# Layer-3 epilogue moved to ScalarE with accumulator sums, and layer-3 quarter 2 split through PSUM between plain and vector-lowered chunks

A Trainium2 kernel in raw Bass, reviewed for correctness before it was run.

## The reference

~~~python
import numpy as np
import jax
import jax.numpy as jnp
def _softmax(x, axis=-1):
    return jax.nn.softmax(x, axis=axis)
def _gelu(x):
    return jax.nn.gelu(x, approximate=True)
def _silu(x):
    return jax.nn.silu(x)
def _sigmoid(x):
    return jax.nn.sigmoid(x)
def _layernorm(x, axis=-1, eps=1e-05):
    m = jnp.mean(x, axis=axis, keepdims=True)
    v = jnp.var(x, axis=axis, keepdims=True)
    return (x - m) / jnp.sqrt(v + eps)
def _scatter_add(tgt, idx, src, axis=0):
    return tgt.at[idx].add(src)
def _segment_sum(src, seg, n):
    return jax.ops.segment_sum(src, seg, n)
kernel_name = 'mk_rec_standalone_d1_rec_r8_745814'
def setup_inputs(seed: int=0):
    np.random.seed(seed)
    _w = jnp.asarray
    def _rec_inputs():
        import jax
        import jax.numpy as jnp
        _rk = jax.random.key(seed)
        r_x0 = -0.000292821 + 1.00034 * jax.random.normal(jax.random.fold_in(_rk, 1), (512, 32, 64), jnp.float32)
        return r_x0
    r_x0 = _rec_inputs()
    def _L0_rec_setup():
        import jax, jax.numpy as jnp
        import numpy as np
        B, M, D = (256, 32, 64)
        SIZES = (128, 128, 128)
        def _cin(x0, Ws, bs):
            h = x0
            outs = []
            n = len(Ws)
            for i in range(n):
                H = h.shape[1]
                Wk = Ws[i].reshape(Ws[i].shape[0], H, M)
                xk = jax.nn.relu(jnp.einsum('bhd,bmd,ohm->bod', h, x0, Wk) + bs[i][None, :, None])
                if i != n - 1:
                    half = xk.shape[1] // 2
                    outs.append(xk[:, :half])
                    h = xk[:, half:]
                else:
                    outs.append(xk)
            return jnp.concatenate([o.sum(axis=-1) for o in outs], axis=1)
        key = jax.random.key(seed)
        ks = jax.random.split(key, 7)
        x0 = jax.random.normal(ks[0], (B, M, D), dtype=jnp.float32)
        inp = {'x0': x0}
        prev = M
        for i, s in enumerate(SIZES):
            inp[f'W{i + 1}'] = jax.random.normal(ks[1 + 2 * i], (s, prev * M), dtype=jnp.float32) * 0.05
            inp[f'b{i + 1}'] = jnp.zeros((s,), dtype=jnp.float32)
            prev = s // 2 if i != len(SIZES) - 1 else s
        return inp
    _L0_rec_all = _L0_rec_setup()
    _L0_rec_in = {k: v for k, v in _L0_rec_all.items() if k in ('W1', 'b1', 'W2', 'b2', 'W3', 'b3')}
    del _L0_rec_all
    return {'r_x0': r_x0, 'L0_rec_W1': _L0_rec_in['W1'], 'L0_rec_b1': _L0_rec_in['b1'], 'L0_rec_W2': _L0_rec_in['W2'], 'L0_rec_b2': _L0_rec_in['b2'], 'L0_rec_W3': _L0_rec_in['W3'], 'L0_rec_b3': _L0_rec_in['b3']}
def reference(r_x0, L0_rec_W1, L0_rec_b1, L0_rec_W2, L0_rec_b2, L0_rec_W3, L0_rec_b3):
    import jax
    import jax.numpy as jnp
    def _L0_rec_ref(x0, W1, b1, W2, b2, W3, b3):
        import jax, jax.numpy as jnp
        import numpy as np
        B, M, D = (256, 32, 64)
        SIZES = (128, 128, 128)
        def _cin(x0, Ws, bs):
            h = x0
            outs = []
            n = len(Ws)
            for i in range(n):
                H = h.shape[1]
                Wk = Ws[i].reshape(Ws[i].shape[0], H, M)
                xk = jax.nn.relu(jnp.einsum('bhd,bmd,ohm->bod', h, x0, Wk) + bs[i][None, :, None])
                if i != n - 1:
                    half = xk.shape[1] // 2
                    outs.append(xk[:, :half])
                    h = xk[:, half:]
                else:
                    outs.append(xk)
            return jnp.concatenate([o.sum(axis=-1) for o in outs], axis=1)
        return _cin(x0, (W1, W2, W3), (b1, b2, b3))
    y = _L0_rec_ref(r_x0, L0_rec_W1, L0_rec_b1, L0_rec_W2, L0_rec_b2, L0_rec_W3, L0_rec_b3)
    return y
_drawn_inputs = setup_inputs
def setup_inputs(seed=0):
    import zlib
    import numpy as np
    out = dict(_drawn_inputs(seed))
    spreads = {'L0_rec_b1': (0.0, 0.34), 'L0_rec_b2': (0.0, 0.398), 'L0_rec_b3': (0.0, 0.358)}
    factors = {}
    for name, (base, spread) in spreads.items():
        noise = np.random.default_rng([zlib.crc32(name.encode()), seed]).standard_normal(out[name].shape)
        drawn = base * np.exp(spread * noise) if base else spread * noise
        out[name] = jnp.asarray(drawn.astype(out[name].dtype))
    for name, factor in factors.items():
        out[name] = (out[name] * factor).astype(out[name].dtype)
    return out
~~~

## The kernel before

This version passed the check below.

~~~python
import concourse.bass as bass
from concourse import mybir
from contextlib import ExitStack
import numpy as np
B, M, D = 512, 32, 64
HID, OUT = 64, 128
TOK = B * D
T = 512
BT = T // D
TILES = TOK // T
BLK = 32
NB = 128 // BLK
XC = M // NB
G = 4
ROWS = 128 + XC
Q = 4
MIXED = 2
PARTS = {1: 2, 2: 1}
HEADS = 2
WARM = 3, 2
HEAD = G + 1
FIRST = 2
XSLOTS, PSLOTS, HSLOTS, LSLOTS = 4, 4, 4, 3
BANKS = 2
BLOCKS = B // 128
def x_rows():
    n = np.arange(ROWS)
    return (n % BLK + XC * (n // BLK)) % M
def shift_rows():
    p = np.arange(128)[:, None]
    return p % BLK, x_rows()[p + np.arange(XC)[None, :]]
def live(t):
    return 0 <= t < TILES
def kind(i, layer, q):
    if layer == 0:
        return "plain" if i < HEADS else "pool"
    return ("vector", "pool", "mixed" if PARTS[layer] else "plain", "pool")[q]
def parts(i, layer, q):
    k = kind(i, layer, q)
    return slice(G, G) if k == "plain" else slice(G - PARTS[layer], G) if k == "mixed" else slice(0, G)
def chunk_order(layer):
    whole = [G * MIXED + c for c in range(G - PARTS[layer])]
    return [c for c in range(G * Q) if c not in whole] + whole
ORDER = {layer: chunk_order(layer) for layer in (1, 2)}
NP = {layer: G * (Q - 1) + PARTS[layer] for layer in (1, 2)}
def spread_by_act(t):
    return t == 0
GROUPS = [(i, layer, q) for i in range(TILES + 2) for layer in range(3) if live(i - layer)
          for q in range(Q if layer else 1)]
def numbered(*kinds):
    return {g: n for n, g in enumerate(g for g in GROUPS if kind(*g) in kinds)}
POOL_NO, VECTOR_NO, PLAIN_NO = numbered("pool", "mixed"), numbered("vector"), numbered("plain", "mixed")
SPLIT_NO, SLOT_NO = numbered("pool", "vector", "mixed"), numbered("pool", "plain", "mixed")
SPLITS, SLOTTED = list(SPLIT_NO), list(SLOT_NO)
LAYER_NO = {u: n for n, u in enumerate((i, layer) for i in range(TILES + 2) for layer in range(3) if live(i - layer))}
LAYERS = list(LAYER_NO)
USE_NO = {u: n for n, u in enumerate((i, layer, lay) for i in range(TILES + 2) for layer in range(3) if live(i - layer)
                                     for lay in range(2 if layer else 1))}
USES = list(USE_NO)
def cin_kernel(nc, xrows, xdup, w1, w1t, w2, w3, bias, ident_in, out):
    f32, f32r = mybir.dt.float32, mybir.dt.float32r
    ALU, ACT, AX = mybir.AluOpType, mybir.ActivationFunctionType, mybir.AxisListType
    ctx = ExitStack()
    with ctx:
        def sb(name, shape, dt=f32):
            return ctx.enter_context(nc.sbuf_tensor(name, shape, dt))
        def ps(name, shape):
            return ctx.enter_context(nc.psum_tensor(name, shape, f32))
        def sem(name):
            return ctx.enter_context(nc.semaphore(name))
        W5 = sb("W5", [128, OUT])
        W1H, W1L = sb("W1H", [128, G, OUT], f32r), sb("W1L", [128, G, OUT], f32r)
        WF = {n: sb(f"WF{n}", [128, G * Q - NP[n], OUT]) for n in (1, 2)}
        WH = {n: sb(f"WH{n}", [128, NP[n], OUT], f32r) for n in (1, 2)}
        WL = {n: sb(f"WL{n}", [128, NP[n], OUT], f32r) for n in (1, 2)}
        bias_sb = sb("bias_sb", [128, 3])
        ident = sb("ident", [128, 128])
        X = sb("X", [128, XSLOTS, XC, T])
        XD = sb("XD", [128, T])
        H = [sb("H2", [128, 2, T]), sb("H3", [128, 2, T])]
        ZN = sb("ZN", [128, T])
        ZS = sb("ZS", [128, PSLOTS, G, T])
        ZH = sb("ZH", [128, HSLOTS, G, T], f32r)
        ZL = sb("ZL", [128, LSLOTS, G, T], f32r)
        R12 = sb("R12", [128, T])
        R3 = sb("R3", [128, T])
        S12 = sb("S12", [128, B + BT])
        S3 = sb("S3", [128, B])
        W1 = X[:, 2, 0, :].rearrange("p (g o) -> p g o", g=G)
        W1T = X[:, 2, 1, :].rearrange("p (g o) -> p g o", g=G)
        staged = X[:, 3, :, :].rearrange("p j (g o) -> p (j g) o", g=G)
        WS = {1: staged[:, 0:NP[1], :], 2: staged[:, NP[1]:NP[1] + NP[2], :]}
        OUTS = X[:, 0, 0:2, :].rearrange("p a (b c) -> p (a b) c", b=2)
        ACC = [ps(f"ACC{n}", [128, T]) for n in range(BANKS)]
        HP = [ps(f"HP{n}", [128, T]) for n in range(BANKS)]
        ZP = ps("ZP", [128, G, T])
        TR = [ZP[:, n, :] for n in range(BLOCKS)]
        w1_loaded, w5_loaded = sem("w1_loaded"), sem("w5_loaded")
        ws_loaded = [sem("ws_loaded2"), sem("ws_loaded3")]
        wf_loaded = [sem("wf_loaded2"), sem("wf_loaded3")]
        bias_loaded, ident_loaded = sem("bias_loaded"), sem("ident_loaded")
        w1_summed, w1_high, w1_low = sem("w1_summed"), sem("w1_high"), sem("w1_low")
        w_high, w_low = sem("w_high"), sem("w_low")
        cleared, blank = sem("cleared"), sem("blank")
        x_rest, first_ready = sem("x_rest"), sem("first_ready")
        x_head = [sem(f"x_head{n}") for n in range(HEADS)]
        x_loaded = [sem(f"x_loaded{n}") for n in range(XSLOTS)]
        xd_loaded = sem("xd_loaded")
        lay1_loaded = [sem("lay1_loaded2"), sem("lay1_loaded3")]
        operand_copied = sem("operand_copied")
        narrow_ready, narrow_used = sem("narrow_ready"), sem("narrow_used")
        product_ready, vector_ready = sem("product_ready"), sem("vector_ready")
        plain_used = sem("plain_used")
        high_ready, high_used = sem("high_ready"), sem("high_used")
        low_by_pool, low_by_dve, low_used = sem("low_by_pool"), sem("low_by_dve"), sem("low_used")
        direct_done = [sem("direct_done2"), sem("direct_done3")]
        hidden_done = [sem("hidden_done2"), sem("hidden_done3")]
        relu_done = [sem(f"relu_done{n}") for n in range(3)]
        sums12, sums3 = sem("sums12"), sem("sums3")
        tr_done, tr12_done = sem("tr_done"), sem("tr12_done")
        outs_ready, out12_ready, stored = sem("outs_ready"), sem("out12_ready"), sem("stored")
        block = ctx.enter_context(nc.Block())
        def wait_low(engine, g):
            if kind(*g) == "vector":
                engine.wait_ge(low_by_dve, VECTOR_NO[g] + 1)
            else:
                engine.wait_ge(low_by_pool, POOL_NO[g] + 1)
        def wait_relu(engine, i, layer):
            engine.wait_ge(relu_done[layer], i - layer + 1)
        def spread_hidden(engine, t, layer):
            engine.wait_ge(hidden_done[layer], t + 1)
            lay0, lay1 = H[layer][:, 0, :], H[layer][:, 1, :]
            src = HID if layer == 0 else 0
            rows = lay0[src:src + HID, :]
            engine.dma_start(lay1[BLK:BLK + HID, :], rows).then_inc(lay1_loaded[layer], 16)
            engine.dma_start(lay1[0:BLK, :], rows[BLK:HID, :]).then_inc(lay1_loaded[layer], 16)
            engine.dma_start(lay1[128 - BLK:128, :], rows[0:BLK, :]).then_inc(lay1_loaded[layer], 16)
        @block.sync
        def _(sp):
            def load_x(t):
                src = bass.AP(xrows.tensor, t * ROWS * T, [[T, 128], [1, XC * T]])
                to = X[:, t % XSLOTS, :, :].rearrange("p j t -> p (j t)")
                sp.dma_start(to, src).then_inc(x_loaded[t % XSLOTS], 16)
            def load_x_part(t, first, end, landed):
                src = bass.AP(xrows.tensor, (t * ROWS + first) * T, [[T, 128], [1, (end - first) * T]])
                to = X[:, t, first:end, :].rearrange("p j t -> p (j t)")
                sp.dma_start(to, src).then_inc(landed, 16)
            def load_xd(t):
                if t >= 1:
                    sp.wait_ge(operand_copied, USE_NO[t - 1, 0, 0] + 1)
                sp.dma_start(XD[:, :], xdup[t, :, :]).then_inc(xd_loaded, 16)
            def load_weights(w, wd):
                n = NP[w + 1]
                sp.dma_start(WS[w + 1], wd[:, 0:n, :]).then_inc(ws_loaded[w], 16)
                sp.dma_start(WF[w + 1][:, :, :], wd[:, n:G * Q, :]).then_inc(wf_loaded[w], 16)
            load_xd(0)
            load_x_part(0, 0, FIRST, x_head[0])
            sp.dma_start(W1, w1[:, 0:G, :]).then_inc(w1_loaded, 16)
            sp.dma_start(W1T, w1t).then_inc(w1_loaded, 16)
            load_x_part(0, FIRST, HEAD, x_rest)
            sp.dma_start(W5[:, :], w1[:, G, :]).then_inc(w5_loaded, 16)
            sp.dma_start(bias_sb[:, :], bias).then_inc(bias_loaded, 16)
            load_xd(1)
            load_x_part(1, 0, HEAD, x_head[1])
            load_weights(0, w2)
            load_x_part(0, HEAD, XC, x_loaded[0])
            load_x_part(1, HEAD, XC, x_loaded[1])
            load_weights(1, w3)
            sp.dma_start(ident[:, :], ident_in).then_inc(ident_loaded, 16)
            for i in range(TILES + 2):
                t = i + 1
                if live(t) and t >= HEADS:
                    load_xd(t)
                    if t == 2:
                        sp.wait_ge(w1_low, 1)
                        sp.wait_ge(plain_used, HEADS)
                    if t == 3:
                        sp.wait_ge(w_low, 2)
                    if t >= XSLOTS:
                        sp.wait_ge(product_ready, SLOT_NO[t - XSLOTS + 2, 2, Q - 1] + 1)
                    load_x(t)
                if live(i) and not spread_by_act(i):
                    spread_hidden(sp, i, 0)
                if live(i - 1) and not spread_by_act(i - 1):
                    spread_hidden(sp, i - 1, 1)
            for n in range(BLOCKS - 1):
                sp.wait_ge(outs_ready, n + 1)
                sp.dma_start(out[128 * n:128 * n + 128, :], OUTS[:, n, :]).then_inc(stored, 16)
            last = BLOCKS - 1
            sp.wait_ge(out12_ready, 1)
            sp.dma_start(out[128 * last:B, 0:OUT], OUTS[:, last, 0:OUT]).then_inc(stored, 16)
            sp.wait_ge(outs_ready, BLOCKS)
            sp.dma_start(out[128 * last:B, OUT:2 * OUT], OUTS[:, last, OUT:2 * OUT]).then_inc(stored, 16)
            sp.wait_ge(stored, 16 * (BLOCKS + 1))
        @block.vector
        def _(dve):
            nc.vector.memset(S12[HID:2 * HID, 0:BT], 0.0).then_inc(cleared, 1)
            nc.vector.memset(S12[0:HID, B:B + BT], 0.0).then_inc(cleared, 1)
            def sum_w1():
                dve.wait_ge(w1_loaded, 32)
                w = W1[:, 1:G, :]
                nc.vector.tensor_tensor(w, w, W1T[:, 1:G, :], ALU.add).then_inc(w1_summed, 1)
            def low_w1():
                dve.wait_ge(w1_high, 1)
                nc.vector.tensor_tensor(W1L[:, :, :], W1, W1H[:, :, :], ALU.subtract).then_inc(w1_low, 1)
            def low_weights(w):
                dve.wait_ge(w_high, w + 1)
                nc.vector.tensor_tensor(WL[w + 1][:, :, :], WS[w + 1], WH[w + 1][:, :, :], ALU.subtract).then_inc(w_low, 1)
            def h_over(u, chunks):
                bank = HP[u % BANKS][:, :]
                p, c = bank.ap
                return bass.AP(bank.tensor, bank.offset, [list(p), [0, chunks], list(c)])
            def product(i, layer, q):
                g = i, layer, q
                t, u = i - layer, USE_NO[i, layer, q // 2]
                dve.wait_ge(operand_copied, u + 1)
                if layer == 0:
                    if i < HEADS:
                        dve.wait_ge(x_head[i], 16)
                    else:
                        dve.wait_ge(x_loaded[i % XSLOTS], 16 * (i // XSLOTS + 1))
                if layer == 1 and q == 1 and t < HEADS:
                    dve.wait_ge(x_loaded[t], 16)
                h = h_over(u, G)
                x = X[:, t % XSLOTS, G * (q % 2):G * (q % 2) + G, :]
                if kind(*g) == "vector":
                    if VECTOR_NO[g] >= 1:
                        dve.wait_ge(low_by_dve, VECTOR_NO[g])
                    nc.vector.tensor_tensor(ZP[:, :, :], h, x, ALU.mult).then_inc(vector_ready, 1)
                    return
                m = SLOT_NO[g]
                if g == (0, 0, 0):
                    c = slice(0, FIRST)
                    nc.vector.tensor_tensor(ZS[:, m, c, :], h_over(u, FIRST), x[:, c, :], ALU.mult).then_inc(first_ready, 1)
                    sum_w1()
                    dve.wait_ge(x_rest, 16)
                    c = slice(FIRST, G)
                    nc.vector.tensor_tensor(ZS[:, m, c, :], h_over(u, G - FIRST), x[:, c, :],
                                            ALU.mult).then_inc(product_ready, 1)
                    return
                if m >= PSLOTS:
                    before = SLOTTED[m - PSLOTS]
                    if kind(*before) != "pool":
                        dve.wait_ge(plain_used, PLAIN_NO[before] + 1)
                    if kind(*before) != "plain":
                        dve.wait_ge(low_by_pool, POOL_NO[before] + 1)
                nc.vector.tensor_tensor(ZS[:, m % PSLOTS, :, :], h, x, ALU.mult).then_inc(product_ready, 1)
            def narrow(i):
                u = USE_NO[i, 0, 0]
                if i >= 1:
                    dve.wait_ge(narrow_used, i)
                nc.vector.tensor_tensor(ZN[:, :], HP[u % BANKS][:, :], X[:, i % XSLOTS, G, :],
                                        ALU.mult).then_inc(narrow_ready, 1)
            def low(i, layer, q):
                n = SPLIT_NO[i, layer, q]
                if n >= LSLOTS:
                    dve.wait_ge(low_used, n - LSLOTS + 1)
                dve.wait_ge(high_ready, n + 1)
                nc.vector.tensor_tensor(ZL[:, n % LSLOTS, :, :], ZP[:, :, :], ZH[:, n % HSLOTS, :, :],
                                        ALU.subtract).then_inc(low_by_dve, 1)
            def sum12(i):
                lo, hi = (0 if live(i) else HID), (2 * HID if live(i - 1) else HID)
                if live(i):
                    dve.wait_ge(relu_done[0], i + 1)
                if live(i - 1):
                    dve.wait_ge(relu_done[1], i)
                nc.vector.reduce_sum(S12[lo:hi, BT * i:BT * i + BT],
                                     R12[lo:hi, :].rearrange("p (b d) -> p b d", d=D), AX.X).then_inc(sums12, 1)
            def sum3(t):
                dve.wait_ge(relu_done[2], t + 1)
                nc.vector.reduce_sum(S3[:, BT * t:BT * t + BT],
                                     R3[:, :].rearrange("p (b d) -> p b d", d=D), AX.X).then_inc(sums3, 1)
            def gather12(n):
                if n < BLOCKS - 1:
                    dve.wait_ge(tr_done, n + 1)
                else:
                    dve.wait_ge(tr12_done, BLOCKS)
                tr, o = TR[n], OUTS[:, n, :]
                nc.vector.tensor_copy(o[:, 0:HID], tr[:, 0:HID])
                last = nc.vector.tensor_copy(o[:, HID:2 * HID], tr[:, OUT + HID:2 * OUT])
                if n == BLOCKS - 1:
                    last.then_inc(out12_ready, 1)
            def gather3(n):
                dve.wait_ge(tr_done, n + 1)
                nc.vector.tensor_copy(OUTS[:, n, OUT:2 * OUT], TR[n][:, 2 * OUT:3 * OUT]).then_inc(outs_ready, 1)
            for i in range(TILES + 3):
                if live(i):
                    product(i, 0, 0)
                    narrow(i)
                if i == 2:
                    low_weights(1)
                if live(i - 1):
                    product(i, 1, 0)
                    if i == 1:
                        low_weights(0)
                        sum12(0)
                        low_w1()
                    product(i, 1, 1)
                    if i == 1:
                        low(i, 1, 0)
                    product(i, 1, 2)
                if 1 <= i - 1 <= TILES:
                    sum12(i - 1)
                if live(i - 1):
                    if i > 1:
                        low(i, 1, 0)
                    product(i, 1, 3)
                if live(i - 2):
                    product(i, 2, 0)
                    product(i, 2, 1)
                    if i == TILES + 1:
                        low(i, 2, 0)
                    product(i, 2, 2)
                    if live(i - 3):
                        sum3(i - 3)
                    if i <= TILES:
                        low(i, 2, 0)
                    product(i, 2, 3)
            for n in range(BLOCKS - 1):
                gather12(n)
                gather3(n)
            gather12(BLOCKS - 1)
            sum3(TILES - 1)
            gather3(BLOCKS - 1)
        @block.gpsimd
        def _(pool):
            nc.gpsimd.memset(R3[:, :], 0.0).then_inc(blank, 1)
            for g in POOL_NO:
                n, m = SPLIT_NO[g], SLOT_NO[g]
                if n >= LSLOTS:
                    pool.wait_ge(low_used, n - LSLOTS + 1)
                pool.wait_ge(high_ready, n + 1)
                c = parts(*g)
                nc.gpsimd.tensor_tensor(ZL[:, n % LSLOTS, c, :], ZS[:, m % PSLOTS, c, :], ZH[:, n % HSLOTS, c, :],
                                        ALU.subtract).then_inc(low_by_pool, 1)
        @block.scalar
        def _(act):
            def wait_use(u):
                i, layer, lay = USES[u]
                if layer == 0:
                    act.wait_ge(narrow_ready, i + 1)
                else:
                    act.wait_ge(product_ready, SLOT_NO[i, layer, 2 * lay + 1] + 1)
            def copy_operand(i, layer, lay):
                u, t = USE_NO[i, layer, lay], i - layer
                if layer == 0:
                    act.wait_ge(xd_loaded, 16 * (t + 1))
                    src = XD[:, :]
                else:
                    if lay == 0:
                        act.wait_ge(direct_done[layer - 1], t + 1)
                    else:
                        act.wait_ge(lay1_loaded[layer - 1], 48 * (t + 1))
                    src = H[layer - 1][:, lay, :]
                if u >= BANKS:
                    wait_use(u - BANKS)
                nc.scalar.activation(HP[u % BANKS][:, :], src, ACT.Copy).then_inc(operand_copied, 1)
            def high(i, layer, q):
                g = i, layer, q
                if kind(*g) == "plain":
                    return
                n = SPLIT_NO[g]
                if n >= HSLOTS:
                    act.wait_ge(high_used, n - HSLOTS + 1)
                    wait_low(act, SPLITS[n - HSLOTS])
                c = parts(*g)
                if kind(*g) == "vector":
                    act.wait_ge(vector_ready, VECTOR_NO[g] + 1)
                    src = ZP[:, c, :]
                else:
                    act.wait_ge(product_ready, SLOT_NO[g] + 1)
                    src = ZS[:, SLOT_NO[g] % PSLOTS, c, :]
                nc.scalar.activation(ZH[:, n % HSLOTS, c, :], src, ACT.Copy).then_inc(high_ready, 1)
            def relu(t, layer):
                acc = ACC[LAYER_NO[t + layer, layer] % BANKS]
                if layer == 0 and t < HEADS:
                    act.wait_ge(narrow_used, t + 1)
                else:
                    act.wait_ge(low_used, SPLIT_NO[t + layer, layer, Q - 1 if layer else 0] + 1)
                b = bias_sb[:, layer:layer + 1]
                if layer == 2:
                    if t >= 1:
                        act.wait_ge(sums3, t)
                    nc.scalar.activation(R3[:, :], acc[:, :], ACT.Relu, bias=b).then_inc(relu_done[2], 1)
                    return
                hid, rest = (slice(HID, 2 * HID), slice(0, HID))[::1 if layer == 0 else -1]
                if t >= 1:
                    act.wait_ge(operand_copied, USE_NO[t + layer, layer + 1, 1] + 1)
                nc.scalar.activation(H[layer][hid, 0, :], acc[hid, :], ACT.Relu,
                                     bias=b[hid, :]).then_inc(hidden_done[layer], 1)
                nc.scalar.activation(H[layer][rest, 0, :], acc[hid, :], ACT.Relu,
                                     bias=b[hid, :]).then_inc(direct_done[layer], 1)
                if (t, layer) == (0, 0):
                    copy_operand(1, 1, 0)
                if spread_by_act(t):
                    spread_hidden(act, t, layer)
                if t + layer >= 1:
                    act.wait_ge(sums12, t + layer)
                nc.scalar.activation(R12[rest, :], acc[rest, :], ACT.Relu,
                                     bias=b[rest, :]).then_inc(relu_done[layer], 1)
            def high_w1():
                act.wait_ge(w1_summed, 1)
                nc.scalar.activation(W1H[:, :, :], W1, ACT.Copy).then_inc(w1_high, 1)
            def high_weights(w):
                act.wait_ge(ws_loaded[w], 16)
                nc.scalar.activation(WH[w + 1][:, :, :], WS[w + 1], ACT.Copy).then_inc(w_high, 1)
            copy_operand(0, 0, 0)
            for i in range(TILES + 2):
                if i == 1:
                    high(1, 1, 0)
                if live(i - 1):
                    copy_operand(i, 1, 1)
                if live(i):
                    high(i, 0, 0)
                if live(i - 1) and i >= 2:
                    high(i, 1, 0)
                if live(i - 2):
                    relu(i - 2, 1)
                if i == 1:
                    relu(1, 0)
                    copy_operand(2, 0, 0)
                if live(i - 2):
                    copy_operand(i, 2, 0)
                if live(i - 1):
                    high(i, 1, 1)
                if i == TILES + 1:
                    copy_operand(i, 2, 1)
                    high(i, 2, 0)
                if live(i - 3):
                    relu(i - 3, 2)
                if live(i - 1):
                    high(i, 1, 2)
                if live(i - 2) and i <= TILES:
                    copy_operand(i, 2, 1)
                if live(i - 1):
                    high(i, 1, 3)
                if i == 0:
                    high_w1()
                    act.wait_ge(bias_loaded, 16)
                    copy_operand(1, 0, 0)
                if live(i) and i != 1:
                    relu(i, 0)
                if live(i - 2) and i <= TILES:
                    high(i, 2, 0)
                if live(i + 1) and i >= 2:
                    copy_operand(i + 1, 0, 0)
                if live(i - 2):
                    high(i, 2, 1)
                if live(i) and i >= 1:
                    copy_operand(i + 1, 1, 0)
                if i < 2:
                    high_weights(i)
                if live(i - 2):
                    high(i, 2, 2)
                    high(i, 2, 3)
            relu(TILES - 1, 2)
        @block.tensor
        def _(pe):
            def wait_bank(i, layer):
                n = LAYER_NO[i, layer]
                if n >= BANKS:
                    wait_relu(pe, *LAYERS[n - BANKS])
                return ACC[n % BANKS][:, :]
            def plain(g, acc, w, chunks, first):
                m = SLOT_NO[g]
                if g == (0, 0, 0):
                    pe.wait_ge(first_ready, 1)
                else:
                    pe.wait_ge(product_ready, m + 1)
                for n, c in enumerate(chunks):
                    if g == (0, 0, 0) and c == FIRST:
                        pe.wait_ge(product_ready, m + 1)
                    last = nc.tensor.matmul(acc, w[:, n, :], ZS[:, m % PSLOTS, c, :], start=(first and n == 0), stop=False)
                last.then_inc(plain_used, 1)
            def split_high(g, acc, wh, wl, first):
                n, chunks = SPLIT_NO[g], range(G)[parts(*g)]
                pe.wait_ge(high_ready, n + 1)
                for k, c in enumerate(chunks):
                    nc.tensor.matmul(acc, wl[:, k, :], ZH[:, n % HSLOTS, c, :], start=(first and k == 0), stop=False)
                for k, c in enumerate(chunks):
                    last = nc.tensor.matmul(acc, wh[:, k, :], ZH[:, n % HSLOTS, c, :], start=False, stop=False)
                last.then_inc(high_used, 1)
            def split_low(g, acc, wh, end):
                n, chunks = SPLIT_NO[g], range(G)[parts(*g)]
                wait_low(pe, g)
                for k, c in enumerate(chunks):
                    last = nc.tensor.matmul(acc, wh[:, k, :], ZL[:, n % LSLOTS, c, :],
                                            start=False, stop=(end and k == len(chunks) - 1))
                last.then_inc(low_used, 1)
            def narrow(i, acc, end):
                pe.wait_ge(narrow_ready, i + 1)
                nc.tensor.matmul(acc, W5[:, :], ZN[:, :], start=False, stop=end).then_inc(narrow_used, 1)
            def layer1(i):
                g, acc = (i, 0, 0), wait_bank(i, 0)
                if i == 0:
                    pe.wait_ge(w1_summed, 1)
                    pe.wait_ge(w5_loaded, 16)
                if i == HEADS:
                    pe.wait_ge(w1_low, 1)
                if kind(*g) == "plain":
                    plain(g, acc, W1, range(G), True)
                    narrow(i, acc, True)
                else:
                    split_high(g, acc, W1H, W1L, True)
                    narrow(i, acc, False)
                    split_low(g, acc, W1H, True)
            def group(i, layer, q, acc):
                g = i, layer, q
                if kind(*g) in ("plain", "mixed"):
                    plain(g, acc, WF[layer], range(parts(*g).start), False)
                if kind(*g) != "plain":
                    k = ORDER[layer].index(G * q + parts(*g).start)
                    wh, wl = WH[layer][:, k:k + G, :], WL[layer][:, k:k + G, :]
                    split_high(g, acc, wh, wl, q == 0)
                    split_low(g, acc, wh, q == Q - 1)
            def turn12(n):
                a = 128 * n
                nc.tensor.transpose(TR[n][:, 0:OUT], S12[:, a:a + 128], ident[:, :])
                nc.tensor.transpose(TR[n][:, OUT:2 * OUT], S12[:, a + BT:a + BT + 128],
                                    ident[:, :]).then_inc(tr12_done, 1)
            def turn3(n):
                a = 128 * n
                nc.tensor.transpose(TR[n][:, 2 * OUT:3 * OUT], S3[:, a:a + 128], ident[:, :]).then_inc(tr_done, 1)
            def keep_warm(acc, count):
                for _ in range(count):
                    nc.tensor.matmul(acc, R3[:, 0:OUT], R3[:, :], start=True, stop=True)
            pe.wait_ge(blank, 1)
            keep_warm(ACC[0][:, :], WARM[0])
            for i in range(TILES + 2):
                if live(i):
                    layer1(i)
                for layer in (1, 2):
                    if not live(i - layer):
                        continue
                    acc = wait_bank(i, layer)
                    if i == 1:
                        keep_warm(acc, WARM[1])
                    if i == layer:
                        pe.wait_ge(wf_loaded[layer - 1], 16)
                        pe.wait_ge(w_low, layer)
                    for q in range(Q):
                        if i == TILES + 1 and q == Q - 1:
                            pe.wait_ge(cleared, 2)
                            pe.wait_ge(ident_loaded, 16)
                            pe.wait_ge(sums12, TILES + 1)
                            pe.wait_ge(sums3, 128 * (BLOCKS - 1) // BT)
                            for n in range(BLOCKS - 1):
                                turn12(n)
                                turn3(n)
                            turn12(BLOCKS - 1)
                        group(i, layer, q, acc)
            pe.wait_ge(sums3, TILES)
            turn3(BLOCKS - 1)
def kernel(**inputs):
    import concourse.bacc as bacc
    from concourse.bass_utils import run_bass_kernel_spmd
    f = {k: np.asarray(v) for k, v in inputs.items()}
    hrow, xrow = shift_rows()
    x = f["r_x0"].reshape(TILES, BT, M, D).transpose(0, 2, 1, 3).reshape(TILES, M, T)
    xdup = np.concatenate([x] * NB, axis=1)
    w = f["L0_rec_W1"].reshape(OUT, M, M)
    w1 = w[:, hrow, xrow[:, :G + 1]].transpose(1, 2, 0)
    w1t = w[:, xrow[:, :G], hrow].transpose(1, 2, 0)
    upper_first = np.r_[HID:OUT, 0:HID]
    def arranged(w, order, chunks):
        w = w.reshape(OUT, HID, M)[order]
        half = (np.arange(128) // BLK)[:, None] % 2
        lays = [w[:, BLK * ((half + lay) % 2) + hrow, xrow] for lay in (0, 1)]
        return np.concatenate(lays, axis=2).transpose(1, 2, 0)[:, chunks]
    arrays = {
        "xrows": x[:, x_rows()], "xdup": xdup, "w1": w1, "w1t": w1t,
        "w2": arranged(f["L0_rec_W2"], upper_first, ORDER[1]),
        "w3": arranged(f["L0_rec_W3"], np.arange(OUT), ORDER[2]),
        "bias": np.stack([f["L0_rec_b1"], f["L0_rec_b2"][upper_first], f["L0_rec_b3"]], axis=1),
        "ident": np.eye(128, dtype=x.dtype),
    }
    arrays = {"in_" + k: np.ascontiguousarray(v) for k, v in arrays.items()}
    nc = bacc.Bacc("TRN2", target_bir_lowering=False, num_devices=1)
    args = [nc.dram_tensor(k, v.shape, mybir.dt.from_np(v.dtype), kind="ExternalInput").ap() for k, v in arrays.items()]
    args.append(nc.dram_tensor("out", (B, 2 * OUT), mybir.dt.float32, kind="ExternalOutput").ap())
    cin_kernel(nc, *args)
    return run_bass_kernel_spmd(nc, [arrays], core_ids=[0]).results[0]["out"]
~~~

## The change

The change rebalances work between VectorE, ScalarE and GpSimd for the third layer. Quarter 2 of layer 3 becomes a "half" group: two chunks go to SBUF for plain fp32 matmuls, and two go to PSUM, where ScalarE takes the high part and VectorE the low part. The layer-3 ReLU now runs in place on its accumulator bank as eight activations per tile, each writing one batch column of `S3` through `accum_out`. VectorE's `sum3` and the `sums3` semaphore are therefore dropped, and the warm-up matmuls read a dedicated `BLANK` buffer.

~~~diff
--- before.py
+++ after.py
@@ -14,9 +14,9 @@
 G = 4
 ROWS = 128 + XC
 Q = 4
 MIXED = 2
-PARTS = {1: 2, 2: 1}
+PARTS = {1: 2, 2: 2}
 HEADS = 2
 WARM = 3, 2
 HEAD = G + 1
 FIRST = 2
@@ -33,12 +33,12 @@
     return 0 <= t < TILES
 def kind(i, layer, q):
     if layer == 0:
         return "plain" if i < HEADS else "pool"
-    return ("vector", "pool", "mixed" if PARTS[layer] else "plain", "pool")[q]
+    return ("vector", "pool", "mixed" if layer == 1 else "half", "pool")[q]
 def parts(i, layer, q):
     k = kind(i, layer, q)
-    return slice(G, G) if k == "plain" else slice(G - PARTS[layer], G) if k == "mixed" else slice(0, G)
+    return slice(G, G) if k == "plain" else slice(G - PARTS[layer], G) if k in ("mixed", "half") else slice(0, G)
 def chunk_order(layer):
     whole = [G * MIXED + c for c in range(G - PARTS[layer])]
     return [c for c in range(G * Q) if c not in whole] + whole
 ORDER = {layer: chunk_order(layer) for layer in (1, 2)}
@@ -48,10 +48,10 @@
 GROUPS = [(i, layer, q) for i in range(TILES + 2) for layer in range(3) if live(i - layer)
           for q in range(Q if layer else 1)]
 def numbered(*kinds):
     return {g: n for n, g in enumerate(g for g in GROUPS if kind(*g) in kinds)}
-POOL_NO, VECTOR_NO, PLAIN_NO = numbered("pool", "mixed"), numbered("vector"), numbered("plain", "mixed")
-SPLIT_NO, SLOT_NO = numbered("pool", "vector", "mixed"), numbered("pool", "plain", "mixed")
+POOL_NO, VECTOR_NO, PLAIN_NO = numbered("pool", "mixed"), numbered("vector", "half"), numbered("plain", "mixed", "half")
+SPLIT_NO, SLOT_NO = numbered("pool", "vector", "mixed", "half"), numbered("pool", "plain", "mixed", "half")
 SPLITS, SLOTTED = list(SPLIT_NO), list(SLOT_NO)
 LAYER_NO = {u: n for n, u in enumerate((i, layer) for i in range(TILES + 2) for layer in range(3) if live(i - layer))}
 LAYERS = list(LAYER_NO)
 USE_NO = {u: n for n, u in enumerate((i, layer, lay) for i in range(TILES + 2) for layer in range(3) if live(i - layer)
@@ -82,9 +82,9 @@
         ZS = sb("ZS", [128, PSLOTS, G, T])
         ZH = sb("ZH", [128, HSLOTS, G, T], f32r)
         ZL = sb("ZL", [128, LSLOTS, G, T], f32r)
         R12 = sb("R12", [128, T])
-        R3 = sb("R3", [128, T])
+        BLANK = sb("BLANK", [128, T])
         S12 = sb("S12", [128, B + BT])
         S3 = sb("S3", [128, B])
         W1 = X[:, 2, 0, :].rearrange("p (g o) -> p g o", g=G)
         W1T = X[:, 2, 1, :].rearrange("p (g o) -> p g o", g=G)
@@ -115,14 +115,14 @@
         low_by_pool, low_by_dve, low_used = sem("low_by_pool"), sem("low_by_dve"), sem("low_used")
         direct_done = [sem("direct_done2"), sem("direct_done3")]
         hidden_done = [sem("hidden_done2"), sem("hidden_done3")]
         relu_done = [sem(f"relu_done{n}") for n in range(3)]
-        sums12, sums3 = sem("sums12"), sem("sums3")
+        sums12 = sem("sums12")
         tr_done, tr12_done = sem("tr_done"), sem("tr12_done")
         outs_ready, out12_ready, stored = sem("outs_ready"), sem("out12_ready"), sem("stored")
         block = ctx.enter_context(nc.Block())
         def wait_low(engine, g):
-            if kind(*g) == "vector":
+            if kind(*g) in ("vector", "half"):
                 engine.wait_ge(low_by_dve, VECTOR_NO[g] + 1)
             else:
                 engine.wait_ge(low_by_pool, POOL_NO[g] + 1)
         def wait_relu(engine, i, layer):
@@ -241,10 +241,18 @@
                 if m >= PSLOTS:
                     before = SLOTTED[m - PSLOTS]
                     if kind(*before) != "pool":
                         dve.wait_ge(plain_used, PLAIN_NO[before] + 1)
-                    if kind(*before) != "plain":
+                    if kind(*before) in ("pool", "mixed"):
                         dve.wait_ge(low_by_pool, POOL_NO[before] + 1)
+                if kind(*g) == "half":
+                    whole, halved = slice(0, parts(*g).start), parts(*g)
+                    nc.vector.tensor_tensor(ZS[:, m % PSLOTS, whole, :], h_over(u, G - PARTS[layer]), x[:, whole, :],
+                                            ALU.mult).then_inc(product_ready, 1)
+                    dve.wait_ge(low_by_dve, VECTOR_NO[g])
+                    nc.vector.tensor_tensor(ZP[:, halved, :], h_over(u, PARTS[layer]), x[:, halved, :],
+                                            ALU.mult).then_inc(vector_ready, 1)
+                    return
                 nc.vector.tensor_tensor(ZS[:, m % PSLOTS, :, :], h, x, ALU.mult).then_inc(product_ready, 1)
             def narrow(i):
                 u = USE_NO[i, 0, 0]
                 if i >= 1:
@@ -255,9 +263,10 @@
                 n = SPLIT_NO[i, layer, q]
                 if n >= LSLOTS:
                     dve.wait_ge(low_used, n - LSLOTS + 1)
                 dve.wait_ge(high_ready, n + 1)
-                nc.vector.tensor_tensor(ZL[:, n % LSLOTS, :, :], ZP[:, :, :], ZH[:, n % HSLOTS, :, :],
+                c = parts(i, layer, q)
+                nc.vector.tensor_tensor(ZL[:, n % LSLOTS, c, :], ZP[:, c, :], ZH[:, n % HSLOTS, c, :],
                                         ALU.subtract).then_inc(low_by_dve, 1)
             def sum12(i):
                 lo, hi = (0 if live(i) else HID), (2 * HID if live(i - 1) else HID)
                 if live(i):
@@ -265,12 +274,8 @@
                 if live(i - 1):
                     dve.wait_ge(relu_done[1], i)
                 nc.vector.reduce_sum(S12[lo:hi, BT * i:BT * i + BT],
                                      R12[lo:hi, :].rearrange("p (b d) -> p b d", d=D), AX.X).then_inc(sums12, 1)
-            def sum3(t):
-                dve.wait_ge(relu_done[2], t + 1)
-                nc.vector.reduce_sum(S3[:, BT * t:BT * t + BT],
-                                     R3[:, :].rearrange("p (b d) -> p b d", d=D), AX.X).then_inc(sums3, 1)
             def gather12(n):
                 if n < BLOCKS - 1:
                     dve.wait_ge(tr_done, n + 1)
                 else:
@@ -286,8 +291,10 @@
             for i in range(TILES + 3):
                 if live(i):
                     product(i, 0, 0)
                     narrow(i)
+                if live(i - 3) and i <= TILES + 1:
+                    low(i - 1, 2, 2)
                 if i == 2:
                     low_weights(1)
                 if live(i - 1):
                     product(i, 1, 0)
@@ -307,25 +314,21 @@
                     product(i, 1, 3)
                 if live(i - 2):
                     product(i, 2, 0)
                     product(i, 2, 1)
+                    low(i, 2, 0)
+                    product(i, 2, 2)
+                    product(i, 2, 3)
                     if i == TILES + 1:
-                        low(i, 2, 0)
-                    product(i, 2, 2)
-                    if live(i - 3):
-                        sum3(i - 3)
-                    if i <= TILES:
-                        low(i, 2, 0)
-                    product(i, 2, 3)
+                        low(i, 2, 2)
             for n in range(BLOCKS - 1):
                 gather12(n)
                 gather3(n)
             gather12(BLOCKS - 1)
-            sum3(TILES - 1)
             gather3(BLOCKS - 1)
         @block.gpsimd
         def _(pool):
-            nc.gpsimd.memset(R3[:, :], 0.0).then_inc(blank, 1)
+            nc.gpsimd.memset(BLANK[:, :], 0.0).then_inc(blank, 1)
             for g in POOL_NO:
                 n, m = SPLIT_NO[g], SLOT_NO[g]
                 if n >= LSLOTS:
                     pool.wait_ge(low_used, n - LSLOTS + 1)
@@ -363,9 +366,9 @@
                 if n >= HSLOTS:
                     act.wait_ge(high_used, n - HSLOTS + 1)
                     wait_low(act, SPLITS[n - HSLOTS])
                 c = parts(*g)
-                if kind(*g) == "vector":
+                if kind(*g) in ("vector", "half"):
                     act.wait_ge(vector_ready, VECTOR_NO[g] + 1)
                     src = ZP[:, c, :]
                 else:
                     act.wait_ge(product_ready, SLOT_NO[g] + 1)
@@ -378,11 +381,13 @@
                 else:
                     act.wait_ge(low_used, SPLIT_NO[t + layer, layer, Q - 1 if layer else 0] + 1)
                 b = bias_sb[:, layer:layer + 1]
                 if layer == 2:
-                    if t >= 1:
-                        act.wait_ge(sums3, t)
-                    nc.scalar.activation(R3[:, :], acc[:, :], ACT.Relu, bias=b).then_inc(relu_done[2], 1)
+                    for n in range(BT):
+                        d = slice(D * n, D * n + D)
+                        last = nc.scalar.activation(acc[:, d], acc[:, d], ACT.Relu, bias=b,
+                                                    accum_out=S3[:, BT * t + n:BT * t + n + 1])
+                    last.then_inc(relu_done[2], 1)
                     return
                 hid, rest = (slice(HID, 2 * HID), slice(0, HID))[::1 if layer == 0 else -1]
                 if t >= 1:
                     act.wait_ge(operand_copied, USE_NO[t + layer, layer + 1, 1] + 1)
@@ -505,9 +510,9 @@
                     narrow(i, acc, False)
                     split_low(g, acc, W1H, True)
             def group(i, layer, q, acc):
                 g = i, layer, q
-                if kind(*g) in ("plain", "mixed"):
+                if kind(*g) in ("plain", "mixed", "half"):
                     plain(g, acc, WF[layer], range(parts(*g).start), False)
                 if kind(*g) != "plain":
                     k = ORDER[layer].index(G * q + parts(*g).start)
                     wh, wl = WH[layer][:, k:k + G, :], WL[layer][:, k:k + G, :]
@@ -522,9 +527,9 @@
                 a = 128 * n
                 nc.tensor.transpose(TR[n][:, 2 * OUT:3 * OUT], S3[:, a:a + 128], ident[:, :]).then_inc(tr_done, 1)
             def keep_warm(acc, count):
                 for _ in range(count):
-                    nc.tensor.matmul(acc, R3[:, 0:OUT], R3[:, :], start=True, stop=True)
+                    nc.tensor.matmul(acc, BLANK[:, 0:OUT], BLANK[:, :], start=True, stop=True)
             pe.wait_ge(blank, 1)
             keep_warm(ACC[0][:, :], WARM[0])
             for i in range(TILES + 2):
                 if live(i):
@@ -542,15 +547,15 @@
                         if i == TILES + 1 and q == Q - 1:
                             pe.wait_ge(cleared, 2)
                             pe.wait_ge(ident_loaded, 16)
                             pe.wait_ge(sums12, TILES + 1)
-                            pe.wait_ge(sums3, 128 * (BLOCKS - 1) // BT)
+                            pe.wait_ge(relu_done[2], 128 * (BLOCKS - 1) // BT)
                             for n in range(BLOCKS - 1):
                                 turn12(n)
                                 turn3(n)
                             turn12(BLOCKS - 1)
                         group(i, layer, q, acc)
-            pe.wait_ge(sums3, TILES)
+            pe.wait_ge(relu_done[2], TILES)
             turn3(BLOCKS - 1)
 def kernel(**inputs):
     import concourse.bacc as bacc
     from concourse.bass_utils import run_bass_kernel_spmd
~~~

## The check

The check is the build for the chip, then a run in the instruction-level simulator with its race detector on. The run must end, and the outputs must be finite and agree with the reference within bounds. The ways it can end:

A. it passes
B. a data race: two accesses to the same memory (SBUF, PSUM or DRAM) that nothing orders, a PSUM bank conflict among them
C. a semaphore race: a wait that different increments can meet, or an increment or clear that is not ordered with a wait and can change what the wait sees
D. deadlock or hang: instructions wait on each other for ever, whether the build finds the cycle, the simulator stops, or the run times out
E. NaN or inf turns up in an output or on the way
F. wrong values: finite, but they differ from the reference by more than the check allows
G. a read of memory that was never written or still holds another tile's data, or an access out of bounds
H. the build refuses the kernel: no space, an operand or instruction that the hardware rules do not allow, or a check of the builder such as low-precision accumulation
I. the chip stops the program with an error

## The review, before the run

**Numbering of the new kind.** `VECTOR_NO` now runs (i,1,0), (i,2,0), (i,2,2). VectorE calls `low` in that order. `low(i - 1, 2, 2)` runs at trips 3 to 65 and covers groups 2 to 64; trip 65 adds its own `low(i, 2, 2)`. That gives 64 calls for 64 half groups. `POOL_NO` drops the group, and `wait_low` sends it to `low_by_dve`. `PLAIN_NO` and `SLOT_NO` keep their positions.

**ZP.** The half product writes `ZP[:, 2:4]` after `dve.wait_ge(low_by_dve, VECTOR_NO[g])`, so the low of (i,2,0) is complete. ScalarE reads after `vector_ready`, and VectorE's low follows `high_ready`. The next writer, `product(i+1,1,0)`, waits for every earlier low. Safe.

**ZS.** Only chunks 0:2 of a half slot are written, and only `plain` reads them. The next user waits on `plain_used`. GpSimd never reads that slot. Safe.

**ZH/ZL.** High, low and matmul all use chunks 2:4. Reuse at distances 4 and 3 is still guarded by `high_used`, `wait_low` and `low_used`. Safe.

**Weights.** `NP[2]` is 14, `WF[2]` holds chunks 8 and 9, and `ORDER[2].index(10)` is 8. Quarter 3 starts at 10 and ends at 14. Staging uses 28 of 32 chunk places. SBUF grows by 512 bytes to about 212,032 bytes per partition, under about 212,800.

**Deadlock.** Tensor group (i-1,2,2) waits for a low that VectorE runs in trip i, after `product(i,0,0)` and `narrow(i)`. Those need (i-1,1,3) lowered, an operand copied in ScalarE's trip i-1, an earlier narrow and the x tile that the sync engine loads in its trip i-1. ScalarE's `relu(i-3,2)` comes later and depends on that chain. In trip 65, both lows and all highs precede the waits on them. No cycle found.

**Layer-3 ReLU.** Columns `BT*t+n` cover all 512 columns of `S3`. `relu_done[2]` rises once per tile, on the last of eight in-order activations. The tensor engine's bank wait still covers the in-place write. fp32 output to PSUM is legal. The first three `turn3` calls need 48 tiles and wait for 48.

**Transposes entering ZP.** Before quarter 3 of trip 65 the tensor engine has passed `wait_low` for (65,2,2), so ZP is free.

**The last block, least trusted.** `TR[3]` is one PSUM bank, `ZP[:, 3, :]`. `turn12(3)` writes columns 0:256 and raises `tr12_done`. VectorE's `gather12(3)` then reads columns 0:64 and 192:256. Later `turn3(3)` writes columns 256:384 of the same bank, on all partitions.

Before the change, `sum3(TILES - 1)` stood between `gather12(BLOCKS - 1)` and `gather3(BLOCKS - 1)` on VectorE. The tensor engine's `pe.wait_ge(sums3, TILES)` could only pass after the gather's reads. That was the sole edge from those reads to `turn3(3)`.

Now the wait is `pe.wait_ge(relu_done[2], TILES)`, raised by ScalarE. The chain is tensor quarter 3, `low_used`, `relu(63,2)`, `relu_done[2]`, `turn3(3)`. No VectorE gather lies on it. `out12_ready` goes only to the sync engine. `gather12(3)` waits for `tr12_done >= 4`, which precedes both sides and orders neither against the other.

The bytes are disjoint, but the Trainium skill's PSUM page says two engines in the same bank and quadrant collide even at disjoint columns, and that guards belong on the bank. Blocks 0 to 2 respect this, since `gather12(n)` waits for `tr_done`. Typical timing probably separates the accesses, because quarter 3 and eight activations intervene. A detector using recorded order would still report a tensor write against a vector read in bank 3. A detector comparing only bytes or actual overlap might let it through.

**Numerics.** One more layer-3 chunk uses the high/low split already used elsewhere. Sums remain fp32. No unwritten `S3` column is read.

Chances: A 0.27, B 0.61, C 0.02, D 0.03, E 0.01, F 0.02, G 0.01, H 0.03, I 0.00.

Forecast: B.

## The result

The version failed with a data race.

~~~text
PsumBankConflict: PSUM bank conflict (core 0): PE WRITE(ZP) and the earlier DVE READ(ZP) both use PSUM bank 7, partitions 0-31, and nothing orders them: the earlier instruction is DVE instruction #979 and engine PE is only synchronized with DVE instructions through #968. Two engines may not access one 2048-byte PSUM bank within the same 32-partition quadrant at the same time, reads included and whether or not their bytes overlap (here partitions 0-127 on DVE and 0-127 on PE): the bank is one single-ported RAM per partition and the hardware does not arbitrate. On trn2 the NEFF runs to completion and NRT reports TRAINIUM_NC_ERROR_TYPE_PSUM_COLLISION (NRT_EXEC_COMPLETED_WITH_ERR, code 1004), a colliding read can return corrupted data and a colliding Activation or DVE write is mostly dropped; measured for every pairing of a PE write, an Activation read or write and a DVE read or write in one block, clean across quadrants and across banks. Order the two with a semaphore wait, or put them on different banks. (neuron-cc's scheduler fences such pairs, in a pass concourse does not run; Tile serializes the accesses to each PSUM bank.)
Prior Instruction I-3740 : DVE TensorCopy out=[dt.float32@X_set+832:[[16384, 128], [1, 64]]] in=[dt.float32@ZP_set+1728:[[2048, 128], [1, 64]]]  update:S[out12_ready]++1
Current Instruction I-17506 :  PE Matmult wait:S[relu_done2]>=64 out=[dt.float32@ZP_set+1792:[[2048, 128], [1, 128]]] in=[dt.float32@ident_set:[[128, 128], [1, 128]], dt.float32@S3_set+384:[[512, 128], [1, 128]]] start_tensor_calc=True stop_tensor_calc=True is_transpose=True tile_size=(128, 128) tile_position=(0, 0)  update:S[tr_done]++1
  Fil
~~~

## The repair

A later version passed the same check. Against the failing version:

~~~diff
--- before.py
+++ after.py
@@ -555,6 +555,7 @@
                             turn12(BLOCKS - 1)
                         group(i, layer, q, acc)
             pe.wait_ge(relu_done[2], TILES)
+            pe.wait_ge(out12_ready, 1)
             turn3(BLOCKS - 1)
 def kernel(**inputs):
     import concourse.bacc as bacc
~~~

## Why

The fault is a removed ordering edge on one PSUM bank. Its two ends are `gather12(BLOCKS - 1)` on VectorE and the last `turn3(BLOCKS - 1)` on the tensor engine.

**The bank.** `BLOCKS` is 512 / 128 = 4, and `TR[3]` is `ZP[:, 3, :]`, a single 2 KiB bank (bank 7 in the message).
- The prior instruction reads `ZP_set+1728`. That is 3 × 512 + 192, or `tr[:, OUT + HID:2 * OUT]`. It writes `X_set+832`, which is 3 × 256 + 64 in `OUTS`. It is therefore the second copy of `gather12(3)`, the one that raises `out12_ready`.
- The current instruction writes `ZP_set+1792`, or 3 × 512 + 256, from `S3_set+384`. It is `turn3(3)`, whose wait is `relu_done2` >= 64 = `TILES`.

The columns are disjoint, but the bank and quadrants are the same.

**Before the change.** VectorE ran `gather12(BLOCKS - 1)`, then `sum3(TILES - 1)`, then `gather3(BLOCKS - 1)`. The 64th increment of `sums3` therefore came after the gather's reads, so `pe.wait_ge(sums3, TILES)` ordered them before `turn3(3)`. The wait was there for the data in `S3`, and it protected the bank as well.

**After the change.** `sum3` is gone, and ScalarE writes `S3` through `accum_out`. The new `pe.wait_ge(relu_done[2], TILES)` still guards `S3`. Its chain is quarter 3 of the last trip, `low_used`, the last layer-3 ReLU, then `relu_done[2]`, and no gather lies on it. `gather12(3)` waits on `tr12_done`, which orders `turn12(3)` before the gather but says nothing about `turn3(3)`.

**The tool's numbers agree.** Counting VectorE compute instructions from 1 up to the end of the loop:

| Instructions | Count |
|---|---|
| memsets | 2 |
| layer-1 products | 65 |
| `sum_w1` | 1 |
| `narrow` | 64 |
| weight lows | 3 |
| layer-2 products | 256 |
| layer-3 products | 320 |
| `low` | 192 |
| `sum12` | 65 |
| total | 968 |

So #968 is `low(65, 2, 2)`, the last one the tensor engine waits for in `wait_low`. Blocks 0 to 2 then add nine copies and `gather12(3)` adds two, which gives #979.

**The repair.** It adds `pe.wait_ge(out12_ready, 1)` before `turn3(BLOCKS - 1)`. That increment sits on the second copy of `gather12(3)`, so the write now follows the reads by a real semaphore edge. This is a cure, not a silenced check. It closes no cycle, because that gather waits for `tr12_done` and the gathers queued before it on VectorE wait for `tr_done` and those for blocks 0 to 2, all raised earlier on the tensor engine. The `relu_done[2]` wait stays, because it guards `S3`.

**What is not involved.** The "half" kind, its numbering, `PARTS`, `BLANK` and the earlier wait for 48 tiles are untouched by the repair, and that version passed. The in-place ReLU matters only because it moved the `S3` producer off VectorE.

The evidence does not settle whether the two accesses would overlap in time, nor whether any output would have been wrong. The tool named only the second copy. By the code, the first copy of `gather12(3)` was just as unordered.

## On a chip

It can do harm. The tool message and the Trainium skill's PSUM page both say that a tensor-engine write and a VectorE read in one bank and quadrant collide even at disjoint columns, with status 1004 and possibly corrupted reads. That happens only if the two overlap in time: quarter 3 and eight activations on one side run against eleven VectorE copies on the other, and no run shown measured that.

## The review in hindsight

The review was right in both letter and place. The deciding step was to ask what the deleted VectorE instruction had ordered besides its own data: "That was the sole edge from those reads to `turn3(3)`." It then traced the replacement wait back through ScalarE and found that "No VectorE gather lies on it."

It also judged the conflict by bank and not by bytes, which is the rule the tool applied. The tool's synchronisation point, #968, is the `low` that the review named when it said the tensor engine had passed `wait_low` for (65,2,2).

The 0.27 left for a pass rested on a detector that compares "only bytes or actual overlap". The message says that reads are included and that overlapping bytes do not matter. That hedge concerned the checker and not the code, and it did not change the forecast.

## What to carry to other kernels

When a producer moves to another engine, list every ordering its old semaphore gave, not only the data it announced. In-order work in front of the old increment was covered too, and here that was the read of a PSUM bank. Then check each later access to a shared bank, read or write, against every access to that bank from another engine, by bank and quadrant, even where the columns are disjoint.
